# A change to a kernel

A Trainium2 kernel in raw Bass. Each change is traced through the code before it is run; then its result is given, and at the end why.

## The kernel

This version passes the check below.

~~~python
from contextlib import ExitStack
import numpy as np
import concourse.bass as bass
from concourse import mybir
F32 = mybir.dt.float32
I32 = mybir.dt.int32
ALU = mybir.AluOpType
ACT = mybir.ActivationFunctionType
SUMS = 5
BATCH, FIELDS, DIM, HID = 1024, 32, 16, 64
P128 = 128
QUAD = 32
TILES = BATCH // P128
DPP = 4
PPT = DIM // DPP
PAIRS = TILES * PPT
COLS = DPP * P128
CHUNK = COLS // 2
ROT = P128 // FIELDS
L1_FULL = FIELDS // 2 // ROT
L1_TILES = L1_FULL + 1
WHEEL = FIELDS + FIELDS // 2
DVE_PAIRS = 3
MT = FIELDS // 4
GROUP = 4
GROUPS = 2 * MT // GROUP
TPC = FIELDS // PPT
TOP1, TOP2 = 512, 256
M1, M2 = TOP1 // P128, TOP2 // P128
HALF = BATCH // 2
def build_program(nc, dense_t, ids, tables, w0_fwd, w0_bwd, w1_cin, w2_cin,
                  w_top1, b_top1, w_top2, b_top2, w_top3, y_out):
    ctx = ExitStack()
    with ctx:
        def sb(name, shape, dt=F32):
            return ctx.enter_context(nc.sbuf_tensor(name, shape, dt))
        def pb(name, shape):
            return ctx.enter_context(nc.psum_tensor(name, shape, F32))
        def sem(name):
            return ctx.enter_context(nc.semaphore(name))
        ids_sb = sb("ids_sb", [P128, FIELDS], I32)
        rows = sb("rows", [P128, FIELDS, DIM])
        rows4 = sb("rows4", [P128, DIM, 4, FIELDS])
        ident = sb("ident", [P128, P128])
        x4 = sb("x4", [P128, 2, COLS])
        rot = sb("rot", [P128, 2, L1_TILES, COLS])
        z1 = sb("z1", [P128, 2, L1_TILES, COLS])
        xb = sb("xb", [P128, PPT, MT, COLS])
        z = sb("z", [P128, 2, 2, GROUP, COLS])
        r12 = sb("r12", [P128, PPT, COLS])
        r3 = sb("r3", [HID, PPT, COLS])
        r = [r12[0:HID, :, :], r12[HID:P128, :, :], r3[:, :, :]]
        zacc = [sb("zacc12", [P128, COLS]), sb("zacc3", [HID, COLS])]
        zsum = [sb("zsum12", [P128, BATCH]), sb("zsum3d", [HID + DIM, BATCH])]
        w0_sb = sb("w0_sb", [P128, L1_TILES, HID])
        w0b_sb = sb("w0b_sb", [P128, L1_FULL, HID])
        w1_sb = sb("w1_sb", [P128, 2 * MT, HID])
        w2_sb = sb("w2_sb", [P128, 2 * MT, HID])
        wt1_sb = sb("wt1_sb", [P128, 2, TOP1])
        wt2_sb = sb("wt2_sb", [P128, M1, TOP2])
        wt3_sb = sb("wt3_sb", [P128, M2])
        bt1_sb = sb("bt1_sb", [P128, M1])
        bt2_sb = sb("bt2_sb", [P128, M2])
        rot0_rows = z[:, 1, :, :, :].rearrange("p s g n -> p (s g n)")[:, 0:DPP * FIELDS * (FIELDS // 2 + 1)]\
            .rearrange("p (d w) -> p d w", d=DPP)
        h1 = xb[:, 0, :, :].rearrange("p (h m) n -> p h m n", h=2)
        h2 = xb[:, 1, 0:2 * M2, :].rearrange("p (h m) n -> p h m n", h=2)
        y_sb = xb[0:1, 2, 0:2, :].rearrange("p h n -> p (h n)")
        wheel = nc.dram_tensor("wheel", (PPT, WHEEL, COLS), F32, kind="Internal").ap()
        xk = [pb(f"xk{n}", [P128, 2, COLS]) for n in (2, 3)]
        acc1 = pb("acc_l1", [P128, COLS])
        acc = [pb(f"acc_l23_{n}", [P128, COLS]) for n in range(2)]
        turned = pb("turned", [P128, COLS])
        rot0_ps = [xk[0][:, 0, :], xk[0][:, 1, :], xk[1][:, 0, :], xk[1][:, 1, :], acc[0][0:FIELDS, :]]
        h1_ps = [xk[0][:, 0, :], xk[0][:, 1, :], xk[1][:, 0, :], xk[1][:, 1, :]]
        h2_ps = [acc[0][:, :], acc[1][:, :]]
        y_ps = [turned[0:1, :], acc1[QUAD:QUAD + 1, :]]
        ids_loaded = [sem(f"ids_loaded{c}") for c in range(PPT)]
        gathered = [sem(f"gathered{c}") for c in range(PPT)]
        gather_let_go = sem("gather_let_go")
        ident_zero, ident_ready = sem("ident_zero"), sem("ident_ready")
        cin_w_loaded = [sem("w0_loaded"), sem("w1_loaded"), sem("w2_loaded")]
        w0_ready = sem("w0_ready")
        tower_loaded = sem("tower_loaded")
        rows_spread = sem("rows_spread")
        pair_turned = sem("pair_turned")
        rot0_spread = sem("rot0_spread")
        rot0_turned = sem("rot0_turned")
        x4_ready = sem("x4_ready")
        wheel_stored = [sem(f"wheel_stored{s}") for s in range(2)]
        rot_loaded = [sem(f"rot_loaded{s}") for s in range(2)]
        xb_loaded = [sem(f"xb_loaded{s}") for s in range(PPT)]
        z1_ready = sem("z1_ready")
        l1_done = sem("l1_done")
        z_ready = [sem("z2_ready"), sem("z3_ready")]
        z_used = [sem("z2_used"), sem("z3_used")]
        r_ready = [sem(f"r{n}_ready") for n in (1, 2, 3)]
        xk_ready = [sem("xk2_ready"), sem("xk3_ready")]
        summed = [sem("summed12"), sem("summed3")]
        h1_done, h1_ready = sem("h1_done"), sem("h1_ready")
        h2_done, h2_ready = sem("h2_done"), sem("h2_ready")
        y_done, y_ready, y_stored = sem("y_done"), sem("y_ready"), sem("y_stored")
        def wait(eng, s, value):
            if not isinstance(value, int) or value > 0:
                eng.wait_ge(s, value)
        def in_range(t):
            return not isinstance(t, int) or 0 <= t < PAIRS
        def alone(p):
            return in_range(p - 3) != in_range(p - 5)
        def steps(eng, step, last, first=0, peeled=2):
            for tile in range(first, peeled):
                for j in range(PPT):
                    step(tile, j)
            with eng.Fori(peeled, last + 1) as tile:
                for j in range(PPT):
                    step(tile, j)
            for tile in range(last + 1, TILES + 2):
                for j in range(PPT):
                    step(tile, j)
        block = ctx.enter_context(nc.Block())
        @block.sync
        def _(sp):
            def load_ids(tile, c):
                sp.dma_start(ids_sb[:, TPC * c:TPC * (c + 1)],
                             ids[bass.ts(tile, P128), TPC * c:TPC * (c + 1)]).then_inc(ids_loaded[c], 16)
            for c in range(PPT):
                load_ids(0, c)
            sp.dma_start(w0_sb[:, 0:L1_FULL, :], w0_fwd[:, 0:L1_FULL, :]).then_inc(cin_w_loaded[0], 16)
            sp.dma_start(w0_sb[0:FIELDS, L1_FULL, :], w0_fwd[0:FIELDS, L1_FULL, :]).then_inc(cin_w_loaded[0], 16)
            sp.dma_start(w0b_sb[:, :, :], w0_bwd).then_inc(cin_w_loaded[0], 16)
            sp.dma_start(w1_sb[:, :, :], w1_cin).then_inc(cin_w_loaded[1], 16)
            sp.dma_start(w2_sb[:, :, :], w2_cin).then_inc(cin_w_loaded[2], 16)
            for dst, src in ((wt1_sb[:, 0, :], w_top1[0:P128, :]), (wt1_sb[0:HID + DIM, 1, :], w_top1[P128:, :]),
                             (wt2_sb[:, :, :], w_top2), (wt3_sb[:, :], w_top3), (bt1_sb[:, :], b_top1),
                             (bt2_sb[:, :], b_top2), (zsum[1][HID:HID + DIM, :], dense_t)):
                sp.dma_start(dst, src).then_inc(tower_loaded, 16)
            def spread_fields(t, jj):
                wait(sp, z_ready[1], GROUPS * (t - 4) + GROUPS)
                for q in range(4):
                    src = wheel[jj, q:, :]
                    src = bass.AP(src.tensor, src.offset, [[0, QUAD], [4 * COLS, MT], [1, COLS]])
                    sp.dma_start(xb[QUAD * q:QUAD * (q + 1), jj, :, :], src).then_inc(xb_loaded[jj], 16)
            def step(tile, j):
                t = PPT * tile + j
                slot = j % 2
                if in_range(t - 2) and not (isinstance(t, int) and t < PPT + 2):
                    spread_fields(t - 2, (j - 2) % PPT)
                if in_range(t):
                    sp.wait_ge(x4_ready, t + 1)
                    sp.dma_start(wheel[j], x4[0:WHEEL, slot, :]).then_inc(wheel_stored[slot], 16)
                    sp.wait_ge(wheel_stored[slot], 16 * (2 * tile + j // 2 + 1))
                    for g in range(ROT if not isinstance(t, int) or t > 0 else 0):
                        tiles = L1_TILES if g == 0 else L1_FULL
                        src = wheel[j, g:, :]
                        src = bass.AP(src.tensor, src.offset, [[COLS, FIELDS], [ROT * COLS, tiles], [1, COLS]])
                        sp.dma_start(rot[FIELDS * g:FIELDS * (g + 1), slot, 0:tiles, :], src)\
                            .then_inc(rot_loaded[slot], 16)
                if isinstance(t, int) and t < PPT:
                    spread_fields(t, j)
                c = (j + 2) % PPT
                nxt = tile + (1 if j < 2 else 2)
                if not isinstance(nxt, int) or nxt < TILES:
                    sp.wait_ge(gathered[c], 16 * TPC * nxt)
                    load_ids(nxt, c)
            for c in range(2):
                sp.wait_ge(gathered[c], 16 * TPC)
                load_ids(1, c)
            steps(sp, step, TILES - 3)
            sp.wait_ge(y_ready, 2)
            sp.dma_start(y_out, y_sb).then_inc(y_stored, 16)
            sp.wait_ge(y_stored, 16)
        @block.gpsimd
        def _(pool):
            def gather(tile, c):
                pool.wait_ge(ids_loaded[c], 16 * (tile + 1))
                wait(pool, rows_spread, PPT * tile)
                pool.sem_inc(gather_let_go, 1)
                for n in range(TPC * c, TPC * (c + 1)):
                    pool.indirect_dma_start(
                        out=rows[:, n, :], out_offset=None, in_=tables[n],
                        in_offset=bass.IndirectOffsetOnAxis(ap=ids_sb[:, n:n + 1], axis=0),
                    ).then_inc(gathered[c], 16)
            def dim_sum(n, tile, jj):
                if jj == 0:
                    return
                t = PPT * tile + jj
                out, zs = (r12, zsum[0]) if n == 0 else (r3, zsum[1][0:HID, :])
                pool.wait_ge(r_ready[n + 1], t + 1)
                wait(pool, summed[n], SUMS * tile + jj - 1)
                first = out[:, 0, :] if jj == 1 else zacc[n][:, :]
                pool.tensor_tensor(zacc[n][:, :], first, out[:, jj, :], ALU.add).then_inc(summed[n], 1)
                if jj == PPT - 1:
                    pool.wait_ge(summed[n], SUMS * tile + 3)
                    pool.tensor_tensor(zacc[n][:, 0:CHUNK], zacc[n][:, 0:CHUNK], zacc[n][:, CHUNK:COLS], ALU.add)\
                        .then_inc(summed[n], 1)
                    pool.wait_ge(summed[n], SUMS * tile + 4)
                    pool.tensor_tensor(zs[:, bass.ts(tile, P128)], zacc[n][:, 0:P128], zacc[n][:, P128:CHUNK], ALU.add)\
                        .then_inc(summed[n], 1)
            pool.memset(ident[:, :], 0.0).then_inc(ident_zero, 1)
            pool.wait_ge(ident_zero, 1)
            pool.affine_select(out=ident[:, :], in_=ident[:, :], compare_op=ALU.not_equal, fill=1.0, base=0,
                               pattern=[[-1, P128]], channel_multiplier=1).then_inc(ident_ready, 1)
            for c in range(PPT):
                gather(0, c)
            def step(tile, j):
                t = PPT * tile + j - 1
                if in_range(t) and not (isinstance(t, int) and t < DVE_PAIRS):
                    slot = (j - 1) % 2
                    if isinstance(t, int) and t == DVE_PAIRS:
                        pool.wait_ge(z1_ready, 2 * DVE_PAIRS)
                    pool.wait_ge(rot_loaded[slot], 16 * ROT * (2 * tile + (j - 1) // 2 + slot))
                    pool.wait_ge(x4_ready, t + 1)
                    wait(pool, l1_done, t - 1)
                    pool.tensor_tensor(z1[:, slot, 0:L1_FULL, :],
                                       x4[:, slot, :].unsqueeze(1).broadcast_to([P128, L1_FULL, COLS]),
                                       rot[:, slot, 0:L1_FULL, :], ALU.mult).then_inc(z1_ready, 1)
                    pool.tensor_tensor(z1[0:FIELDS, slot, L1_FULL, :], x4[0:FIELDS, slot, :],
                                       rot[0:FIELDS, slot, L1_FULL, :], ALU.mult).then_inc(z1_ready, 1)
                if not isinstance(tile, int) or tile + 1 < TILES:
                    gather(tile + 1, j)
                for n in range(2):
                    lag = 4 + 2 * n
                    i, jj = tile + (j - lag) // PPT, (j - lag) % PPT
                    if not isinstance(i, int) or 0 <= i < TILES:
                        dim_sum(n, i, jj)
            steps(pool, step, TILES - 2)
        @block.scalar
        def _(act):
            def spread_rows(tile, pairs=range(PPT)):
                if pairs[0] == 0:
                    for c in range(PPT):
                        act.wait_ge(gathered[c], 16 * TPC * (tile + 1))
                    wait(act, pair_turned, PPT * tile)
                for jj in pairs:
                    dims = slice(DPP * jj, DPP * (jj + 1))
                    src = rows[:, :, dims].rearrange("p m d -> p d m").unsqueeze(2).broadcast_to([P128, DPP, 4, FIELDS])
                    nc.scalar.activation(rows4[:, dims, :, :], src, ACT.Copy).then_inc(rows_spread, 1)
            def relu(n, tile, jj, done, done_at, sums, halves):
                act.wait_ge(done, done_at)
                wait(act, summed[n // 2], SUMS * (tile - 1) + max(jj, 1))
                if halves:
                    for c in range(2):
                        last = nc.scalar.activation(r[n][:, jj, CHUNK * c:CHUNK * (c + 1)],
                                                    sums[HID * c:HID * (c + 1), 0:CHUNK], ACT.Relu)
                else:
                    side = HID * (n - 1)
                    last = nc.scalar.activation(r[n][:, jj, :], sums[side:side + HID, :], ACT.Relu)
                last.then_inc(r_ready[n], 1)
            def spread(n, t, jj, u):
                act.wait_ge(r_ready[n], t + 1)
                wait(act, z_ready[n], GROUPS * (t - 1) + GROUPS // 2 * (u + 1))
                if u == 0:
                    for q in (0, 2):
                        last = nc.scalar.activation(xk[n][QUAD * q:QUAD * (q + 2), 0, :], r[n][:, jj, :], ACT.Copy)
                else:
                    for q in range(4):
                        k0 = QUAD * ((q + 1) % 2)
                        last = nc.scalar.activation(xk[n][QUAD * q:QUAD * (q + 1), 1, :], r[n][k0:k0 + QUAD, jj, :],
                                                    ACT.Copy)
                last.then_inc(xk_ready[n], 1)
            def to_sbuf(p, tile, j):
                slot = j % 2
                act.wait_ge(pair_turned, p + 1)
                wait(act, z1_ready, 2 * (p - 2) + 2)
                wait(act, xb_loaded[j], 16 * 4 * tile)
                nc.scalar.activation(x4[:, slot, :], turned[:, :], ACT.Copy).then_inc(x4_ready, 1)
            nc.scalar.preload_act_table(ACT.Relu)
            def step(tile, j):
                p = PPT * tile + j
                t1, t2 = p - 2, p - 4
                if in_range(t1):
                    relu(0, tile + (j - 2) // PPT, (j - 2) % PPT, l1_done, t1 + 1, acc1, True)
                    if isinstance(t1, int) and t1 == 2:
                        spread_rows(1)
                    spread(0, t1, (j - 2) % PPT, 0)
                if in_range(t2):
                    spread(1, t2, j, 0)
                if in_range(p):
                    to_sbuf(p, tile, j)
                if in_range(t1):
                    spread(0, t1, (j - 2) % PPT, 1)
                if in_range(t2):
                    spread(1, t2, j, 1)
                if j == PPT - 1 and (not isinstance(tile, int) or tile + 1 < TILES):
                    spread_rows(tile + 1)
                t = p - 3
                if in_range(t):
                    relu(1, tile + (j - 3) // PPT, (j - 3) % PPT, z_used[0], GROUPS * (t + 1), acc[j % 2], alone(p))
                t = p - 5
                if in_range(t):
                    relu(2, tile + (j - 5) // PPT, (j - 5) % PPT, z_used[1], GROUPS * (t + 1), acc[j % 2], alone(p))
            spread_rows(0, range(2))
            to_sbuf(0, 0, 0)
            spread_rows(0, range(2, PPT))
            to_sbuf(1, 0, 1)
            act.wait_ge(wheel_stored[0], 16)
            to_sbuf(2, 0, 2)
            relu(0, 0, 0, l1_done, 1, acc1, True)
            spread(0, 0, 0, 0)
            spread(0, 0, 0, 1)
            to_sbuf(3, 0, 3)
            relu(0, 0, 1, l1_done, 2, acc1, True)
            spread(0, 1, 1, 0)
            spread(0, 1, 1, 1)
            relu(1, 0, 0, z_used[0], GROUPS, acc[1], True)
            steps(act, step, TILES - 2, first=1, peeled=3)
            act.wait_ge(tower_loaded, 16 * 7)
            for half in range(2):
                for m in range(M1):
                    act.wait_ge(h1_done, M1 * half + m + 1)
                    nc.scalar.activation(h1[:, half, m, :], h1_ps[m], ACT.Relu, bias=bt1_sb[:, m:m + 1])\
                        .then_inc(h1_ready, 1)
            for half in range(2):
                for m in range(M2):
                    act.wait_ge(h2_done, M2 * half + m + 1)
                    nc.scalar.activation(h2[:, half, m, :], h2_ps[m], ACT.Relu, bias=bt2_sb[:, m:m + 1])\
                        .then_inc(h2_ready, 1)
            for half in range(2):
                act.wait_ge(y_done, half + 1)
                nc.scalar.activation(y_sb[:, HALF * half:HALF * (half + 1)], y_ps[half], ACT.Copy).then_inc(y_ready, 1)
        @block.vector
        def _(dve):
            dve.wait_ge(cin_w_loaded[0], 48)
            for lo, hi, a in ((QUAD, 2 * QUAD, 0), (2 * QUAD, P128, 0), (0, P128, 1)):
                b = L1_FULL if a else 1
                nc.vector.tensor_tensor(w0_sb[lo:hi, a:b, :], w0_sb[lo:hi, a:b, :], w0b_sb[lo:hi, a:b, :],
                                        ALU.add).then_inc(w0_ready, 1)
            def products(n, t, s, tile_s, g):
                u, v0 = g // 2, GROUP * (g % 2)
                if g == 0:
                    dve.wait_ge(xb_loaded[s], 16 * 4 * (tile_s + 1))
                if g % 2 == 0:
                    dve.wait_ge(xk_ready[n], 2 * t + u + 1)
                wait(dve, z_used[n], GROUPS * t + g - 1)
                nc.vector.tensor_tensor(z[:, n, g % 2, :, :], xb[:, s, v0:v0 + GROUP, :],
                                        xk[n][:, u, :].unsqueeze(1).broadcast_to([P128, GROUP, COLS]),
                                        ALU.mult).then_inc(z_ready[n], 1)
            def first_products(t, slot):
                dve.wait_ge(rot_loaded[slot], 16 * ROT * (t // 2 + slot))
                dve.wait_ge(x4_ready, t + 1)
                wait(dve, l1_done, t - 1)
                nc.vector.tensor_tensor(z1[:, slot, 0:L1_FULL, :],
                                        x4[:, slot, :].unsqueeze(1).broadcast_to([P128, L1_FULL, COLS]),
                                        rot[:, slot, 0:L1_FULL, :], ALU.mult).then_inc(z1_ready, 1)
                nc.vector.tensor_tensor(z1[0:FIELDS, slot, L1_FULL, :], x4[0:FIELDS, slot, :],
                                        rot[0:FIELDS, slot, L1_FULL, :], ALU.mult).then_inc(z1_ready, 1)
            def step(tile, j):
                for g in range(GROUPS):
                    for n, lag in ((0, 3), (1, 5)):
                        t = PPT * tile + j - lag
                        if in_range(t):
                            products(n, t, (j - lag) % PPT, tile + (j - lag) // PPT, g)
                    if isinstance(tile, int) and PPT * tile + j == PPT and g == 1:
                        first_products(2, 0)
            dve.wait_ge(rows_spread, 1)
            for s0, s1 in ((0, 2 * ROT), (2 * ROT, FIELDS // 2 + 1)):
                src = rows4[:, 0:DPP, 0, s0:]
                src = bass.AP(src.tensor, src.offset, [list(src.ap[0]), list(src.ap[1]), [1, s1 - s0], [1, FIELDS]])
                nc.vector.tensor_copy(rot0_rows[:, :, FIELDS * s0:FIELDS * s1].rearrange("p d (s m) -> p d s m", m=FIELDS),
                                      src).then_inc(rot0_spread, 1)
            dve.wait_ge(x4_ready, 1)
            for n in range(2):
                dve.wait_ge(rot0_turned, n + 1)
                last = nc.vector.tensor_tensor(z1[:, 0, 2 * n:2 * n + 2, :],
                                               x4[:, 0, :].unsqueeze(1).broadcast_to([P128, 2, COLS]),
                                               xk[n][:, :, :], ALU.mult)
            last.then_inc(z1_ready, 1)
            dve.wait_ge(rot0_turned, 3)
            nc.vector.tensor_tensor(z1[0:FIELDS, 0, L1_FULL, :], x4[0:FIELDS, 0, :], rot0_ps[L1_FULL],
                                    ALU.mult).then_inc(z1_ready, 1)
            for g in range(GROUPS):
                products(0, 0, 0, 0, g)
                if g == 1:
                    first_products(1, 1)
            steps(dve, step, TILES - 1, first=1)
        @block.tensor
        def _(pe):
            pe.wait_ge(ident_ready, 1)
            def layer1(t, slot, tiles=range(L1_TILES)):
                if tiles[0] == 0:
                    pe.wait_ge(z1_ready, 2 * t + 2)
                    wait(pe, r_ready[0], t)
                for k in tiles:
                    rows_k = P128 if k < L1_FULL else FIELDS
                    for c in range(2):
                        last = nc.tensor.matmul(acc1[HID * c:HID * (c + 1), 0:CHUNK], w0_sb[0:rows_k, k, :],
                                                z1[0:rows_k, slot, k, CHUNK * c:CHUNK * (c + 1)],
                                                start=k == 0, stop=k == L1_TILES - 1)
                if tiles[-1] == L1_TILES - 1:
                    last.then_inc(l1_done, 1)
            weights = (w1_sb, w2_sb)
            def both_layers(p, bank, g):
                pe.wait_ge(z_ready[0], GROUPS * (p - 3) + g + 1)
                pe.wait_ge(z_ready[1], GROUPS * (p - 5) + g + 1)
                for v in range(GROUP):
                    k = GROUP * g + v
                    for n in range(2):
                        last = nc.tensor.matmul(acc[bank][HID * n:HID * (n + 1), :], weights[n][:, k, :],
                                                z[:, n, g % 2, v, :], start=k == 0, stop=k == 2 * MT - 1)
                        if v == GROUP - 1:
                            last.then_inc(z_used[n], 1)
            def one_layer(n, t, bank, g):
                pe.wait_ge(z_ready[n], GROUPS * t + g + 1)
                for v in range(GROUP):
                    k = GROUP * g + v
                    for c in range(2):
                        last = nc.tensor.matmul(acc[bank][HID * c:HID * (c + 1), 0:CHUNK], weights[n][:, k, :],
                                                z[:, n, g % 2, v, CHUNK * c:CHUNK * (c + 1)],
                                                start=k == 0, stop=k == 2 * MT - 1)
                last.then_inc(z_used[n], 1)
            def turn(p, j):
                pe.wait_ge(rows_spread, p + 1)
                wait(pe, x4_ready, p)
                for d in range(DPP):
                    last = nc.tensor.transpose(turned[:, P128 * d:P128 * (d + 1)],
                                               rows4[:, DPP * j + d, :, :].rearrange("p g m -> p (g m)"), ident[:, :])
                last.then_inc(pair_turned, 1)
            def step(tile, j):
                p = PPT * tile + j
                if in_range(p - 3) or in_range(p - 5):
                    wait(pe, r_ready[1], min(p - 4, PAIRS) if isinstance(p, int) else p - 4)
                    wait(pe, r_ready[2], p - 6)
                for g in range(GROUPS):
                    if isinstance(tile, int) and p == PPT:
                        if g == 2:
                            layer1(2, 0)
                    elif g < GROUPS - 1 and in_range(p - 2):
                        layer1(p - 2, j % 2, range(2 * g, min(2 * g + 2, L1_TILES)))
                    if g == GROUPS - 1 and in_range(p):
                        turn(p, j)
                    if in_range(p - 3) and in_range(p - 5):
                        both_layers(p, j % 2, g)
                    elif in_range(p - 3):
                        one_layer(0, p - 3, j % 2, g)
                    elif in_range(p - 5):
                        one_layer(1, p - 5, j % 2, g)
            turn(0, 0)
            for k in range(L1_TILES):
                width = P128 if k < L1_FULL else FIELDS
                if k % 2 == 0 and k < L1_FULL:
                    pe.wait_ge(rot0_spread, k // 2 + 1)
                for d in range(DPP):
                    last = nc.tensor.transpose(rot0_ps[k][:, P128 * d:P128 * (d + 1)],
                                               rot0_rows[:, d, P128 * k:P128 * k + width], ident[:, :])
                if k % 2 == 1 or k == L1_FULL:
                    last.then_inc(rot0_turned, 1)
            turn(1, 1)
            turn(2, 2)
            pe.wait_ge(w0_ready, 3)
            layer1(0, 0)
            turn(3, 3)
            pe.wait_ge(cin_w_loaded[1], 16)
            pe.wait_ge(cin_w_loaded[2], 16)
            for g in range(GROUPS):
                if g == 2:
                    layer1(1, 1)
                one_layer(0, 0, 1, g)
            steps(pe, step, TILES - 1, first=1)
            pe.wait_ge(tower_loaded, 16 * 7)
            for half in range(2):
                cols = slice(HALF * half, HALF * (half + 1))
                for n in range(2):
                    pe.wait_ge(summed[n], SUMS * (TILES // 2) * (half + 1))
                for m in range(M1):
                    if half == 0:
                        pe.wait_ge(z_ready[m // 2], GROUPS * PAIRS)
                    else:
                        pe.wait_ge(h1_ready, m + 1)
                    ms = slice(P128 * m, P128 * (m + 1))
                    nc.tensor.matmul(h1_ps[m], wt1_sb[:, 0, ms], zsum[0][:, cols], start=True, stop=False)
                    nc.tensor.matmul(h1_ps[m], wt1_sb[0:HID + DIM, 1, ms], zsum[1][:, cols], start=False, stop=True)\
                        .then_inc(h1_done, 1)
            for half in range(2):
                for m in range(M2):
                    if half == 0:
                        pe.wait_ge(r_ready[2], PAIRS)
                    else:
                        pe.wait_ge(h2_ready, m + 1)
                    for k in range(M1):
                        pe.wait_ge(h1_ready, M1 * half + k + 1)
                        last = nc.tensor.matmul(h2_ps[m], wt2_sb[:, k, P128 * m:P128 * (m + 1)], h1[:, half, k, :],
                                                start=k == 0, stop=k == M1 - 1)
                    last.then_inc(h2_done, 1)
            pe.wait_ge(x4_ready, PAIRS)
            for k in range(M2):
                for half in range(2):
                    pe.wait_ge(h2_ready, M2 * half + k + 1)
                    last = nc.tensor.matmul(y_ps[half], wt3_sb[:, k:k + 1], h2[:, half, k, :], start=k == 0, stop=k == M2 - 1)
                    if k == M2 - 1:
                        last.then_inc(y_done, 1)
def rotated(w):
    m = np.arange(FIELDS)[None, :, None]
    s = np.arange(ROT)[:, None, None] + ROT * np.arange(L1_TILES)[None, None, :]
    other = (m + s) % FIELDS
    fwd = w[m, other].reshape(P128, L1_TILES, HID)
    bwd = w[other, m].reshape(P128, L1_TILES, HID)[:, :L1_FULL]
    return np.ascontiguousarray(fwd), np.ascontiguousarray(bwd)
def interleaved(w):
    q = np.arange(4)[:, None, None, None]
    hh = np.arange(QUAD)[None, :, None, None]
    u = np.arange(2)[None, None, :, None]
    v = np.arange(MT)[None, None, None, :]
    out = w[4 * v + q, QUAD * ((q + u) % 2) + hh]
    return np.ascontiguousarray(out.reshape(P128, 2 * MT, HID))
def kernel(**inputs):
    import concourse.bacc as bacc
    from concourse.bass_utils import run_bass_kernel_spmd
    a = {k: np.asarray(v) for k, v in inputs.items()}
    w0_fwd, w0_bwd = rotated(a["L0_rec_W0"])
    arrays = {
        "dense_t": np.ascontiguousarray(a["dense_ctx"].T),
        "ids": a["ids"],
        "w0_fwd": w0_fwd, "w0_bwd": w0_bwd,
        "w1_cin": interleaved(a["L0_rec_W1"]), "w2_cin": interleaved(a["L0_rec_W2"]),
        "w_top1": a["W_top1"],
        "b_top1": np.ascontiguousarray(a["b_top1"].reshape(M1, P128).T),
        "w_top2": np.ascontiguousarray(a["W_top2"].reshape(M1, P128, TOP2).transpose(1, 0, 2)),
        "b_top2": np.ascontiguousarray(a["b_top2"].reshape(M2, P128).T),
        "w_top3": np.ascontiguousarray(a["W_top3"].reshape(M2, P128).T),
    }
    for n in range(FIELDS):
        arrays[f"tbl_{n}"] = a[f"tbl_{n}"]
    nc = bacc.Bacc("TRN2", target_bir_lowering=False, num_devices=1)
    aps = {k: nc.dram_tensor(k, v.shape, mybir.dt.from_np(v.dtype), kind="ExternalInput").ap()
           for k, v in arrays.items()}
    y = nc.dram_tensor("y", (1, BATCH), F32, kind="ExternalOutput").ap()
    build_program(nc, aps["dense_t"], aps["ids"], [aps[f"tbl_{n}"] for n in range(FIELDS)],
                  aps["w0_fwd"], aps["w0_bwd"], aps["w1_cin"], aps["w2_cin"], aps["w_top1"],
                  aps["b_top1"], aps["w_top2"], aps["b_top2"], aps["w_top3"], y)
    result = run_bass_kernel_spmd(nc, [arrays], core_ids=[0])
    return result.results[0]["y"].reshape(BATCH, 1)
~~~

## The check

Each version is built for the chip and then run in the instruction-level simulator with its race detector on. The run must end, and the outputs must be finite and agree with the reference within bounds. A version can fail by a data race, a semaphore race, a deadlock, NaN or inf, wrong values, a read of memory that it has not written, or a refusal by the build. The simulator fills memory that was never written with NaN and refuses most reads of bytes that still belong to an earlier tile.

## Change 1, to the kernel above

~~~diff
--- before.py
+++ after.py
@@ -27,8 +27,12 @@
 TPC = FIELDS // PPT
 TOP1, TOP2 = 512, 256
 M1, M2 = TOP1 // P128, TOP2 // P128
+PICKED = 12
+SPREAD = 125
 HALF = BATCH // 2
-def build_program(nc, dense_t, ids, tables, w0_fwd, w0_bwd, w1_cin, w2_cin,
+def small_tables(sizes):
+    return [n for n, size in enumerate(sizes) if size <= 10 * SPREAD and size % SPREAD == 0][:PICKED]
+def build_program(nc, dense_t, ids, ids_picked, tables, w0_fwd, w0_bwd, w1_cin, w2_cin,
                   w_top1, b_top1, w_top2, b_top2, w_top3, y_out):
     ctx = ExitStack()
     with ctx:
@@ -40,6 +44,9 @@
             return ctx.enter_context(nc.semaphore(name))
         ids_sb = sb("ids_sb", [P128, FIELDS], I32)
         rows = sb("rows", [P128, FIELDS, DIM])
+        ids0_sb = sb("ids0_sb", [P128, FIELDS], I32)
+        rows0 = sb("rows0", [P128, FIELDS, DIM])
+        ids_wide = sb("ids_wide", [SPREAD, PICKED, P128], I32)
         rows4 = sb("rows4", [P128, DIM, 4, FIELDS])
         ident = sb("ident", [P128, P128])
         x4 = sb("x4", [P128, 2, COLS])
@@ -61,6 +68,12 @@
         wt3_sb = sb("wt3_sb", [P128, M2])
         bt1_sb = sb("bt1_sb", [P128, M1])
         bt2_sb = sb("bt2_sb", [P128, M2])
+        picked = small_tables([t.shape[0] for t in tables])
+        chunks = [tables[n].shape[0] // SPREAD for n in picked]
+        held = xb[0:SPREAD, 3, 0:4, :].rearrange("p v n -> p (v n)")
+        ids_f = xb[0:SPREAD, 2, 0:PICKED // 4, :].rearrange("p v (i n) -> p (v i) n", n=P128)
+        row_no = {c: xb[0:SPREAD, 1, k, 0:c] for k, c in enumerate(sorted(set(chunks)))}
+        one_hot = [z[0:SPREAD, 0, h, :, :].rearrange("p g n -> p (g n)") for h in range(2)]
         rot0_rows = z[:, 1, :, :, :].rearrange("p s g n -> p (s g n)")[:, 0:DPP * FIELDS * (FIELDS // 2 + 1)]\
             .rearrange("p (d w) -> p d w", d=DPP)
         h1 = xb[:, 0, :, :].rearrange("p (h m) n -> p h m n", h=2)
@@ -78,6 +91,14 @@
         ids_loaded = [sem(f"ids_loaded{c}") for c in range(PPT)]
         gathered = [sem(f"gathered{c}") for c in range(PPT)]
         gather_let_go = sem("gather_let_go")
+        ids0_loaded, wide_loaded = sem("ids0_loaded"), sem("wide_loaded")
+        tables_loaded = sem("tables_loaded")
+        gathered0 = sem("gathered0_rows")
+        row_no_ready = sem("row_no_ready")
+        ids_f_ready = sem("ids_f_ready")
+        one_hot_ready = sem("one_hot_ready")
+        picked_done = sem("picked_done")
+        picked_stored = sem("picked_stored")
         ident_zero, ident_ready = sem("ident_zero"), sem("ident_ready")
         cin_w_loaded = [sem("w0_loaded"), sem("w1_loaded"), sem("w2_loaded")]
         w0_ready = sem("w0_ready")
@@ -123,8 +144,16 @@
             def load_ids(tile, c):
                 sp.dma_start(ids_sb[:, TPC * c:TPC * (c + 1)],
                              ids[bass.ts(tile, P128), TPC * c:TPC * (c + 1)]).then_inc(ids_loaded[c], 16)
+            sp.dma_start(ids0_sb[:, :], ids[0:P128, :]).then_inc(ids0_loaded, 16)
+            sp.dma_start(ids_wide[:, :, :],
+                         bass.AP(ids_picked.tensor, 0, [[0, SPREAD], [P128, PICKED], [1, P128]])).then_inc(wide_loaded, 16)
+            at = 0
+            for n, c in zip(picked, chunks):
+                sp.dma_start(held[:, at:at + c * DIM], tables[n].rearrange("(p c) d -> p (c d)", p=SPREAD))\
+                    .then_inc(tables_loaded, 16)
+                at += c * DIM
             for c in range(PPT):
-                load_ids(0, c)
+                load_ids(1, c)
             sp.dma_start(w0_sb[:, 0:L1_FULL, :], w0_fwd[:, 0:L1_FULL, :]).then_inc(cin_w_loaded[0], 16)
             sp.dma_start(w0_sb[0:FIELDS, L1_FULL, :], w0_fwd[0:FIELDS, L1_FULL, :]).then_inc(cin_w_loaded[0], 16)
             sp.dma_start(w0b_sb[:, :, :], w0_bwd).then_inc(cin_w_loaded[0], 16)
@@ -159,12 +188,9 @@
                     spread_fields(t, j)
                 c = (j + 2) % PPT
                 nxt = tile + (1 if j < 2 else 2)
-                if not isinstance(nxt, int) or nxt < TILES:
-                    sp.wait_ge(gathered[c], 16 * TPC * nxt)
+                if not isinstance(nxt, int) or 2 <= nxt < TILES:
+                    sp.wait_ge(gathered[c], 16 * TPC * (nxt - 1))
                     load_ids(nxt, c)
-            for c in range(2):
-                sp.wait_ge(gathered[c], 16 * TPC)
-                load_ids(1, c)
             steps(sp, step, TILES - 3)
             sp.wait_ge(y_ready, 2)
             sp.dma_start(y_out, y_sb).then_inc(y_stored, 16)
@@ -172,8 +198,9 @@
         @block.gpsimd
         def _(pool):
             def gather(tile, c):
-                pool.wait_ge(ids_loaded[c], 16 * (tile + 1))
-                wait(pool, rows_spread, PPT * tile)
+                pool.wait_ge(ids_loaded[c], 16 * tile)
+                if not isinstance(tile, int) or tile > 1:
+                    pool.wait_ge(rows_spread, PPT * tile)
                 pool.sem_inc(gather_let_go, 1)
                 for n in range(TPC * c, TPC * (c + 1)):
                     pool.indirect_dma_start(
@@ -196,12 +223,20 @@
                     pool.wait_ge(summed[n], SUMS * tile + 4)
                     pool.tensor_tensor(zs[:, bass.ts(tile, P128)], zacc[n][:, 0:P128], zacc[n][:, P128:CHUNK], ALU.add)\
                         .then_inc(summed[n], 1)
+            for c, numbers in row_no.items():
+                pool.iota(numbers, pattern=[[1, c]], base=0, channel_multiplier=c,
+                          allow_small_or_imprecise_dtypes=True).then_inc(row_no_ready, 1)
             pool.memset(ident[:, :], 0.0).then_inc(ident_zero, 1)
             pool.wait_ge(ident_zero, 1)
             pool.affine_select(out=ident[:, :], in_=ident[:, :], compare_op=ALU.not_equal, fill=1.0, base=0,
                                pattern=[[-1, P128]], channel_multiplier=1).then_inc(ident_ready, 1)
-            for c in range(PPT):
-                gather(0, c)
+            pool.wait_ge(ids0_loaded, 16)
+            for n in range(FIELDS):
+                if n not in picked:
+                    pool.indirect_dma_start(
+                        out=rows0[:, n, :], out_offset=None, in_=tables[n],
+                        in_offset=bass.IndirectOffsetOnAxis(ap=ids0_sb[:, n:n + 1], axis=0),
+                    ).then_inc(gathered0, 16)
             def step(tile, j):
                 t = PPT * tile + j - 1
                 if in_range(t) and not (isinstance(t, int) and t < DVE_PAIRS):
@@ -227,13 +262,17 @@
         @block.scalar
         def _(act):
             def spread_rows(tile, pairs=range(PPT)):
-                if pairs[0] == 0:
+                first = isinstance(tile, int) and tile == 0
+                if first:
+                    act.wait_ge(gathered0, 16 * (FIELDS - PICKED))
+                    act.wait_ge(picked_stored, PICKED)
+                else:
                     for c in range(PPT):
-                        act.wait_ge(gathered[c], 16 * TPC * (tile + 1))
-                    wait(act, pair_turned, PPT * tile)
+                        act.wait_ge(gathered[c], 16 * TPC * tile)
+                    act.wait_ge(pair_turned, PPT * tile)
                 for jj in pairs:
                     dims = slice(DPP * jj, DPP * (jj + 1))
-                    src = rows[:, :, dims].rearrange("p m d -> p d m").unsqueeze(2).broadcast_to([P128, DPP, 4, FIELDS])
+                    src = (rows0 if first else rows)[:, :, dims].rearrange("p m d -> p d m").unsqueeze(2).broadcast_to([P128, DPP, 4, FIELDS])
                     nc.scalar.activation(rows4[:, dims, :, :], src, ACT.Copy).then_inc(rows_spread, 1)
             def relu(n, tile, jj, done, done_at, sums, halves):
                 act.wait_ge(done, done_at)
@@ -289,6 +328,9 @@
                 t = p - 5
                 if in_range(t):
                     relu(2, tile + (j - 5) // PPT, (j - 5) % PPT, z_used[1], GROUPS * (t + 1), acc[j % 2], alone(p))
+            for i, n in enumerate(picked):
+                act.wait_ge(picked_done, i + 1)
+                nc.scalar.activation(rows0[:, n, :], acc[i % 2][:, 0:DIM], ACT.Copy).then_inc(picked_stored, 1)
             spread_rows(0, range(2))
             to_sbuf(0, 0, 0)
             spread_rows(0, range(2, PPT))
@@ -320,6 +362,16 @@
                 nc.scalar.activation(y_sb[:, HALF * half:HALF * (half + 1)], y_ps[half], ACT.Copy).then_inc(y_ready, 1)
         @block.vector
         def _(dve):
+            dve.wait_ge(wide_loaded, 16)
+            nc.vector.tensor_copy(ids_f, ids_wide[:, :, :]).then_inc(ids_f_ready, 1)
+            dve.wait_ge(ids_f_ready, 1)
+            dve.wait_ge(row_no_ready, len(row_no))
+            for i, c in enumerate(chunks):
+                wait(dve, picked_done, i - 1)
+                nc.vector.tensor_tensor(one_hot[i % 2][:, 0:c * P128].rearrange("p (c n) -> p c n", c=c),
+                                        ids_f[:, i, :].unsqueeze(1).broadcast_to([SPREAD, c, P128]),
+                                        row_no[c].unsqueeze(2).broadcast_to([SPREAD, c, P128]),
+                                        ALU.is_equal).then_inc(one_hot_ready, 1)
             dve.wait_ge(cin_w_loaded[0], 48)
             for lo, hi, a in ((QUAD, 2 * QUAD, 0), (2 * QUAD, P128, 0), (0, P128, 1)):
                 b = L1_FULL if a else 1
@@ -434,6 +486,16 @@
                         one_layer(0, p - 3, j % 2, g)
                     elif in_range(p - 5):
                         one_layer(1, p - 5, j % 2, g)
+            pe.wait_ge(tables_loaded, 16 * PICKED)
+            at = 0
+            for i, c in enumerate(chunks):
+                pe.wait_ge(one_hot_ready, i + 1)
+                wait(pe, picked_stored, i - 1)
+                for k in range(c):
+                    last = nc.tensor.matmul(acc[i % 2][:, 0:DIM], one_hot[i % 2][:, P128 * k:P128 * (k + 1)],
+                                            held[:, at:at + DIM], start=k == 0, stop=k == c - 1)
+                    at += DIM
+                last.then_inc(picked_done, 1)
             turn(0, 0)
             for k in range(L1_TILES):
                 width = P128 if k < L1_FULL else FIELDS
@@ -510,6 +572,8 @@
     arrays = {
         "dense_t": np.ascontiguousarray(a["dense_ctx"].T),
         "ids": a["ids"],
+        "ids_picked": np.ascontiguousarray(
+            a["ids"][:P128, small_tables([a[f"tbl_{n}"].shape[0] for n in range(FIELDS)])].T),
         "w0_fwd": w0_fwd, "w0_bwd": w0_bwd,
         "w1_cin": interleaved(a["L0_rec_W1"]), "w2_cin": interleaved(a["L0_rec_W2"]),
         "w_top1": a["W_top1"],
@@ -524,7 +588,7 @@
     aps = {k: nc.dram_tensor(k, v.shape, mybir.dt.from_np(v.dtype), kind="ExternalInput").ap()
            for k, v in arrays.items()}
     y = nc.dram_tensor("y", (1, BATCH), F32, kind="ExternalOutput").ap()
-    build_program(nc, aps["dense_t"], aps["ids"], [aps[f"tbl_{n}"] for n in range(FIELDS)],
+    build_program(nc, aps["dense_t"], aps["ids"], aps["ids_picked"], [aps[f"tbl_{n}"] for n in range(FIELDS)],
                   aps["w0_fwd"], aps["w0_bwd"], aps["w1_cin"], aps["w2_cin"], aps["w_top1"],
                   aps["b_top1"], aps["w_top2"], aps["b_top2"], aps["w_top3"], y)
     result = run_bass_kernel_spmd(nc, [arrays], core_ids=[0])
~~~

### Trace

1. Hunks in order.
   - Constants `PICKED = 12`, `SPREAD = 125`, the helper `small_tables`, and a new argument `ids_picked`.
   - New SBUF: `ids0_sb`, `rows0`, `ids_wide`.
   - Views: `held` in xb slot 3, `ids_f` in slot 2, `row_no` in slot 1, `one_hot` in `z[:, 0]`.
   - Nine semaphores.
   - sync: loads for tile 0 and the tables; `load_ids` now starts at tile 1; the prologue waits on `gathered` are gone.
   - gpsimd: iota, 20 gathers into `rows0`, and `gather` recounted by one tile.
   - scalar: `spread_rows` split by `first`; twelve copies from `acc`.
   - vector: id cast and one-hot compares. tensor: selection matmuls into `acc[i % 2]`.
   - host: the `ids_picked` array and its argument.

2. Space. Old bytes per partition:
   - ids 128, rows 2048, rows4 8192, ident 512, x4 4096, rot 20480, z1 20480, xb 65536, z 32768: 154240.
   - r12 and r3 16384, zacc 4096, zsum 8192: 182912.
   - w0 1280, w0b 1024, w1 and w2 8192, wt1 and wt2 8192, small ones 32: 201632.
   - New: 128 + 2048 + 6144 = 8320, total 209952.

   The Trainium skill's SBUF page gives 224 KiB less 16 KiB of scratch, that is about 208 KiB. About 2,900 bytes remain, more than rounding up a few tiny tensors would take. PSUM stays at 4 + 1 + 2 + 1 = 8 banks.

3. View sizes. `held` is 4*512 = 2048 floats; twelve tables of at most 10 chunks use 12*10*16 = 1920. `ids_f` is 3*512 = 1536 = 12*128, contiguous. Each `one_hot` half is 2048 floats, and 10*128 = 1280 suffices. `row_no` indexes k below 8, so at most eight distinct chunk counts fit. The table sizes are left out, as is whether twelve tables qualify; the printed lines cannot decide either.

4. Is the selection arithmetic right? The table load `"(p c) d -> p (c d)"` puts row p*c + k at partition p, columns 16k onward. The iota has `channel_multiplier=c` and pattern [1, c], giving c*p + k. The compare gives one_hot[p, k, n] = (ids[n] == c*p + k). The matmul slice `128*k:128*(k+1)` has 125 rows by 128 columns, against `held[:, at:at + DIM]`, with `at` rising 16 per k and carried across tables. Summing over p and k leaves exactly row ids[n]. `ids_picked` is (12, 128) after `.T`, matching strides [0], [128], [1]. Ids below 1250 are exact in fp32. Each accumulation opens with `start=k == 0`.

5. Operand legality. Vector reads only SBUF, all from partition 0, so start quadrants agree. The matmul writes [128, 16] fp32, inside one bank. Scalar reads PSUM. Gpsimd writes SBUF only. The int32-to-fp32 cast is on Vector, not a DMA.

6. Two-deep rotation, by hand. For i = 0, 1 no reuse waits exist. At i = 2 Vector waits `picked_done` ≥ 1, so matmul 0 has finished reading half 0; PE waits `picked_stored` ≥ 1, so the copy from acc[0] is finished. At i = 11 the values are 10 and 10, covering item 9 in half 1. Scalar waits `picked_done` ≥ i + 1 before its copy. While Scalar reads one bank, PE writes the other. The increments sit on the last matmul and on the copy themselves.

7. Does Vector read its own fresh `ids_f`? `dve.wait_ge(ids_f_ready, 1)` stands between them. `row_no_ready` waits for every iota and `wide_loaded` covers `ids_wide`. PE waits `tables_loaded` for 16*12, all the loads, so out-of-order DMA completion cannot matter.

8. Can real xb contents overwrite the staging early? `spread_fields(0, 0)` through `(3, 3)` have negative z waits, so nothing direct orders them. However sync's step(0, 0) first does `sp.wait_ge(x4_ready, t + 1)`. The first `x4_ready` comes from `to_sbuf(0, 0, 0)`, which waits `pair_turned` ≥ 1 and follows `spread_rows(0, range(2))`, whose wait is `picked_stored` ≥ 12. That covers the matmuls of all twelve items, hence all compares, the cast, the iotas and the table loads. The chain closes slots 1, 2 and 3.

9. The z and acc reuse. `rot0_rows` lies in `z[:, 1]`, disjoint from `one_hot` in `z[:, 0]`. `products(0, 0, ...)` first writes `z[:, 0]` after `xk_ready`, far behind step 8's chain. `rot0_ps[4]` uses acc[0] on PE after `turn(0, 0)` waits `rows_spread` ≥ 1, which also follows `picked_stored` 12.

10. rows0 coverage. 20 gathers give 320 = `16 * (FIELDS - PICKED)`, and Scalar waits for the full count. The twelve other fields come from Scalar's copies, waited through `picked_stored`. Destination columns are disjoint. `ids0_loaded` ≥ 16 guards the offsets.

11. Recounted gathers. The initial `load_ids(1, c)` brings `ids_loaded[c]` to 16; `gather(1, c)` waits 16. `load_ids(2, c)` waits `gathered[c]` ≥ 128, exactly gather 1; `gather(2, c)` waits 32 and `rows_spread` ≥ 8, which is tile 1 spread. Dropping the wait for tile 1 is safe because tile 0 lives in `rows0` and `rows` has no earlier reader. For tile 7: ids wait 112, `gathered` before reload 768, `spread_rows(7)` waits 896. Increments agree throughout.

12. The removed sync prologue. Its waits protected `ids_sb` against tile 0's gathers, which now read `ids0_sb`. For tile 0, j < 2 gives nxt = 1, skipped by `2 <= nxt`; chunks 2 and 3 at tile 1, j = 0, 1 load tile 2, and chunks 0 and 1 do so at tile 0, j = 2, 3. Each chunk gets tiles 2 to 7 once. In the Fori, tile 2 to 5, nxt is 3 to 7.

13. A cycle? Gpsimd reaches `gather(1, 0..3)` at tile 0 with only id loads to wait for, so sync's `gathered[0]` ≥ 128 at step (0, 2) resolves. `gather(2, 0)` needs `rows_spread` 8 from Scalar's `t1 == 2` branch, which waits gathered 128 and `pair_turned` 4, both reachable without gather 2. The select loop among PE, Vector and Scalar needs only loads, iota and ident.

14. More gathers can now be queued: 20 + 32 = 52 before a compute wait. At 128 row descriptors each that is about 6656 pairs, 104 KiB per side; two 16-partition rings at 16 KiB per partition would hold 256 KiB each. That worry fades.

15. Forecast. The riskiest new access is the staging inside xb, closed by `act.wait_ge(picked_stored, PICKED)` ahead of the first `x4_ready`. What remains open is the unseen table sizes and a space margin of about 2,900 bytes. No fault follows from the printed lines, so a pass is expected.

Verdict before the run: it passes the check (chance of passing: 88 in 100).

### Result

The version passed the check.

## Why change 1 passed

A near version failed with a data race:

~~~text
PsumBankConflict: PSUM bank conflict (core 0): Activation READ(turned) and the earlier PE WRITE(turned) both use PSUM bank 7, partitions 0-31, and nothing orders them: the earlier instruction is PE instruction #18 and engine Activation is only synchronized with PE instructions through #10.
Prior Instruction I-2382 :  PE Matmult out=[dt.float32@turned_set+16:[[512, 128], [1, 16]]] in=[dt.float32@xb_set+12560:[[16384, 125], [1, 16]], dt.float32@z_set+2944:[[8192, 125], [1, 128]]] start_tensor_calc=False stop_tensor_calc=True tile_size=(128, 128) tile_position=(0, 0)  update:S[picked_done]++1
[cut]
~~~

From that version to this one:

~~~diff
--- before.py
+++ after.py
@@ -331,5 +331,5 @@
             for i, n in enumerate(picked):
                 act.wait_ge(picked_done, i + 1)
-                nc.scalar.activation(rows0[:, n, :], turned[:, DIM * i:DIM * (i + 1)], ACT.Copy).then_inc(picked_stored, 1)
+                nc.scalar.activation(rows0[:, n, :], acc[i % 2][:, 0:DIM], ACT.Copy).then_inc(picked_stored, 1)
             spread_rows(0, range(2))
             to_sbuf(0, 0, 0)
@@ -491,6 +491,7 @@
             for i, c in enumerate(chunks):
                 pe.wait_ge(one_hot_ready, i + 1)
+                wait(pe, picked_stored, i - 1)
                 for k in range(c):
-                    last = nc.tensor.matmul(turned[:, DIM * i:DIM * (i + 1)], one_hot[i % 2][:, P128 * k:P128 * (k + 1)],
+                    last = nc.tensor.matmul(acc[i % 2][:, 0:DIM], one_hot[i % 2][:, P128 * k:P128 * (k + 1)],
                                             held[:, at:at + DIM], start=k == 0, stop=k == c - 1)
                     at += DIM
~~~

The place most easily broken is the PSUM hand-over in the selection. PE writes item i + 1 while Scalar copies item i out.

In the near version both used `turned`, in different columns of one bank. Scalar's `act.wait_ge(picked_done, i + 1)` orders it behind item i only. The message fits this exactly. The PE write lies at `turned_set+16`, item 1's columns. Its `held` offset 12560 is 12288 + 17·16, so it is the 18th matmul. Its one-hot offset 2944 is 2048 + 7·128, item 1's eighth chunk. Item 0 therefore took ten matmuls, and "only synchronized with PE instructions through #10" is the wait for item 0. The Scalar access is likely the copy of item 0.

The deciding rule is in the message and on the skill's PSUM page: two engines may not use one bank and quadrant at once, even at disjoint columns.

Here `acc[i % 2]` puts neighbouring items in different banks. Item i returns to item i - 2's bank only after `wait(pe, picked_stored, i - 1)`: at i = 2 it asks for 1, at i = 11 for 10. Each half of the change needs the other. Later, `turn(0, 0)` waits for `rows_spread`, which follows all twelve copies.

On a chip. No chip run of this version is shown, and a pass in the simulator leaves that open.

The trace in hindsight. Step 6 decided it: alternate banks plus both waits, recounted as 1 at i = 2 and 10 at i = 11. Step 15 named the xb staging as the riskiest access instead, but the bank hand-over had already been closed.

Step 8 is false in one value: "`spread_fields(0, 0)` through `(3, 3)` have negative z waits". With `GROUPS` = 4 they are -12, -8, -4 and 0; all are skipped, so its conclusion stands.

Steps 3 and 10 rested on unseen table sizes. Step 14's ring capacity was an estimate. The pass settles that the sizes fit and the space suffices.

To carry over. When one engine drains PSUM items while TensorE fills the next, check that the two items lie in different banks or different quadrants, since disjoint columns of one bank and quadrant do not help, and that the return to a bank and quadrant waits for the copy out of it.
